# Token convolution with normalisation, self-attention and a feed-forward block

A Trainium2 kernel in raw Bass, and a series of changes to it. Each change is traced through the code, then its result is given.

The kernel handles eight batches: a five-tap token convolution with ReLU, channel normalisation, layer-normalised self-attention, and a feed-forward stage of `hidden`, `gelu` and `project`, whose result `finish` adds to a residual. The tensor engine does the transposes and products into PSUM, the scalar engine evaluates `Exp` and `Gelu` and copies, the vector engine does statistics, subtractions and final sums, GPSIMD splits values and adds residuals, and the sync queue loads and stores. Values are split into a high and a low part so that products keep their precision. In the last stage the buffers `g`, `g_hi`, `g_lo`, `u_sb` and `o` exist twice and alternate by batch. Each engine runs its own queue, and counting semaphores such as `f_mm`, `g_ok`, `u_mm` and `ll_t_ok` order the engines against each other.

## The inputs

The reference program's inputs, by name, type and shape:

~~~text
x: float32 [8, 750, 80]
L0_tok_W: float32 [128, 400]
L0_tok_b: float32 [128]
L0_tok_gamma: float32 [128]
L0_tok_beta: float32 [128]
L0_ffn_fc1_w: float32 [512, 128]
L0_ffn_fc1_b: float32 [512]
L0_ffn_fc2_w: float32 [64, 512]
L0_ffn_fc2_b: float32 [64]
~~~

## The kernel

This version passes the check below. Parts that the changes do not touch are left out, as marked.

~~~python
import concourse.bass as bass
from concourse import mybir
from contextlib import ExitStack
FP32 = mybir.dt.float32
F32R = mybir.dt.float32r
FP16 = mybir.dt.float16
ALU = mybir.AluOpType
ACT = mybir.ActivationFunctionType
B, L, D = 8, 750, 80
TAPS = 5
C = 128
HID = 512
T = L - (TAPS - 1)
NP = T // 2
P = 128
EPS = 1e-5
NB = -(-NP // P)
NT = 2 * NB
ROWS = [min(P, NP - P * j) for j in range(NB)]
NPE = NP + 1
TPAD = NP + P * NB
ZW = 2 * NPE + P
PF = 2 * D
PB = PF - P
SPAN = 3
NPX = L // 2
XROWS = [min(P, NPX - P * j) for j in range(NB)]
XW = P + SPAN * PB
WPAD = D + P + SPAN * PF
X_DMAS = 5
KC = HID // P
CH = C // 2
RSQRT_STEPS = 10
LN_STEPS = 5 + RSQRT_STEPS
WARM_START = 9
WARM_NORM, WARM_Z = 12, 18
WHOLE = 2
SHIFT = -64.0
def tower_kernel(nc, x, tok_w, tok_b, tok_gamma, tok_beta, fc1_w, fc1_b, fc2_w, fc2_b, consts, out):
    ctx = ExitStack()
    with ctx:
        def sb(name, shape, dt=FP32):
            return ctx.enter_context(nc.sbuf_tensor(name, shape, dt))
        def ps(name, shape, dt=FP32):
            return ctx.enter_context(nc.psum_tensor(name, shape, dt))
        def sem(name):
            return ctx.enter_context(nc.semaphore(name))
        warm = sb("warm", [P, 512], FP16)
        cst = sb("cst", [P, 2 * P])
        interp2, dup = cst[:, 0:P], cst[:, P:2 * P]
        ident = sb("ident", [P, P])[:, :]
        ident16 = sb("ident16", [P, P], FP16)
# ... lines 53 to 56 left out
        beta_c = sb("beta_c", [P, 1])
        fc1_rows = sb("fc1_rows", [P, KC, C])
        fc1_bias = sb("fc1_bias", [P, KC])
        fc2_rows = sb("fc2_rows", [CH, HID])
        fc2_bias = sb("fc2_bias", [P, 1])
# ... lines 62 to 66 left out
        fc1_lo = sb("fc1_lo", [P, HID], F32R)
        fc2_hl = sb("fc2_hl", [P, KC, 2, CH], F32R)
        xin = [sb(f"xin{u}", [P, NB, XW]) for u in range(2)]
        xa_hi = [sb(f"xa_hi{u}", [P, NPX + 1], F32R) for u in range(2)]
# ... lines 71 to 170 left out
        off_ok = sem("off_ok")
        ln_step = sem("ln_step")
        z_ok, z_hi_ok, z_lo_ok = sem("z_ok"), sem("z_hi_ok"), sem("z_lo_ok")
        z_tr = sem("z_tr")
        zt_hi_ok, zt_lo_ok = sem("zt_hi_ok"), sem("zt_lo_ok")
        s_mm = sem("s_mm")
        e_ok = sem("e_ok")
        o_mm = sem("o_mm")
        rden_ok, h2_ok, n_ok = sem("rden_ok"), sem("h2_ok"), sem("n_ok")
        q_ok, ll2_ok, ll_hi_ok, ll_lo_ok = sem("q_ok"), sem("ll2_ok"), sem("ll_hi_ok"), sem("ll_lo_ok")
        r_ok = sem("r_ok")
        ll_tr = sem("ll_tr")
        ll_t_ok = sem("ll_t_ok")
        f_mm = sem("f_mm")
        g_ok = sem("g_ok")
        g_hi_dve, g_hi_act = sem("g_hi_dve"), sem("g_hi_act")
        g_lo_dve, g_lo_pool = sem("g_lo_dve"), sem("g_lo_pool")
        u_mm, u_ok, d_mm, o_ok = sem("u_mm"), sem("u_ok"), sem("d_mm"), sem("o_ok")
        block = ctx.enter_context(nc.Block())
        x_v = x.rearrange("b (p two) d -> b p (two d)", two=2)
        out_v = out.rearrange("b (p two) c -> b p (two c)", two=2)
        FULL = P * (NB - 1)
        def tile_cols(i):
            return (i // NB) * NP + (i % NB) * P
        def split_count(b, k):
            return (KC - 1) * b + k + 1 + (1 if b > WHOLE else 0)
        def last_count(b):
            return b + 1 if b < WHOLE else b
        @block.sync
        def _(sp):
            def load_x(b, u):
                sp.dma_start(xin[u][:, 0:NB - 1, 0:PF], x_v[b, 0:FULL, :].rearrange("(j p) n -> p j n", p=P))\
                  .then_inc(x_in[u], 16)
                sp.dma_start(xin[u][0:XROWS[-1], NB - 1, 0:PF], x_v[b, FULL:NPX, :]).then_inc(x_in[u], 16)
                for s in range(1, SPAN):
                    sp.dma_start(xin[u][:, 0:NB - 1, P + s * PB:P + (s + 1) * PB],
                                 x_v[b, s:s + FULL, P:PF].rearrange("(j p) n -> p j n", p=P)).then_inc(x_in[u], 16)
                at = x_v[b, FULL + 1:FULL + 2, P:PF].offset
                sp.dma_start(xin[u][0:ROWS[-1], NB - 1, PF:XW].rearrange("p (s n) -> p s n", n=PB),
                             bass.AP(tensor=x.tensor, offset=at, ap=[[PF, ROWS[-1]], [PF, SPAN - 1], [1, PB]]))\
                  .then_inc(x_in[u], 16)
            load_x(0, 0)
            load_x(1, 1)
            sp.dma_start(bias_c[:, :], tok_b.rearrange("(p a) -> p a", a=1)).then_inc(bias_in, 16)
            sp.wait_ge(x_tr, 1)
            load_x(2, 0)
            sp.dma_start(cst[:, :], consts[:, 0:2 * P]).then_inc(cst_in, 16)
            sp.dma_start(fc1_rows[:, :, :], fc1_w.rearrange("(k p) c -> p k c", p=P)).then_inc(fc_in, 16)
            sp.dma_start(fc2_rows[:, :], fc2_w).then_inc(fc_in, 16)
            sp.wait_ge(x_tr, 2)
            load_x(3, 1)
            for col, src in ((gamma_c, tok_gamma), (beta_c, tok_beta)):
                sp.dma_start(col[:, :], src.rearrange("(p a) -> p a", a=1)).then_inc(col_in, 16)
            for k in range(KC):
                sp.dma_start(fc1_bias[:, k:k + 1], fc1_b[P * k:P * k + P].rearrange("(p a) -> p a", a=1))\
                  .then_inc(col_in, 16)
            sp.dma_start(fc2_bias[0:CH, :], fc2_b.rearrange("(p a) -> p a", a=1)).then_inc(col_in, 16)
            with sp.Fori(2, B // 2) as i:
                for u in range(2):
                    sp.wait_ge(x_tr, 2 * i + u - 1)
                    load_x(2 * i + u, u)
            def store(b, u, turn):
                sp.wait_ge(o_ok, b + 1)
                sp.dma_start(out_v[b, 0:FULL, :].rearrange("(j p) n -> p j n", p=P),
                             o[u][:, 0:NB - 1, :, :].rearrange("p j t c -> p j (t c)"))\
                  .then_inc(out_done[u], 16)
                sp.dma_start(out_v[b, FULL:NP, :],
                             o[u][0:ROWS[-1], NB - 1, :, :].rearrange("p t c -> p (t c)"))\
                  .then_inc(out_done[u], 16)
            with sp.Fori(0, B // 2) as i:
                for u in range(2):
                    store(2 * i + u, u, i)
            for u in range(2):
                sp.wait_ge(out_done[u], 32 * (B // 2))
        @block.gpsimd
        def _(pool):
            pool.memset(shift_c[:, :], SHIFT).then_inc(cleared, 1)
            pool.memset(wpad[:, 0:D], 0.0)
            pool.memset(wpad[:, D + TAPS * D:], 0.0).then_inc(cleared, 1)
            for u in range(2):
                pool.memset(xa_hi[u][:, NPX:NPX + 1].bitcast(FP32), 0.0)
                pool.memset(xa_lo[u][:, NPX:NPX + 1].bitcast(FP32), 0.0)
                pool.memset(xb_hi[u][:, NP:NPE].bitcast(FP32), 0.0)
                pool.memset(xb_lo[u][:, NP:NPE].bitcast(FP32), 0.0)
            pool.memset(y[:, B * T:], 0.0)
            pool.memset(zt_hi[:, 2 * NPE:], 0.0)
            pool.memset(zt_lo[:, 2 * NPE:], 0.0)
            pool.memset(e[:, :, T:], 1.0)
            pool.memset(u_sb[0][:, NPE:], 0.0)
            pool.memset(u_sb[1][:, NPE:], 0.0).then_inc(r_ok, 1)
            for u in range(2):
                pool.memset(z[u][:, :, C:C + 1], 1.0).then_inc(cleared, 1)
            pool.wait_ge(folded_ok, 1)
            pool.tensor_tensor(fc2_hl[:, :, 1, :], fc2_raw.rearrange("p (k c) -> p k c", c=CH),
                               fc2_hl[:, :, 0, :].bitcast(FP32), ALU.subtract)
            pool.tensor_tensor(fc1_lo[:, :], fc1_raw, fc1_hi[:, :].bitcast(FP32), ALU.subtract)\
                .then_inc(fold_ok, 1)
            def residual(b):
                pool.wait_ge(n_ok, b + 1)
                pool.tensor_tensor(r[:, b, :, :].rearrange("p t c -> p (t c)"),
                                   h2[:, :, :].rearrange("p t c -> p (t c)"),
                                   n[:, :, :].rearrange("p t c -> p (t c)"), ALU.add).then_inc(r_ok, 1)
            with pool.Fori(0, B - 1) as b:
                residual(b)
            def split_g(b, u):
                if not (isinstance(b, int) and b < 2):
                    pool.wait_ge(u_mm, b - 1)
                for k in range(KC if b == WHOLE else KC - 1):
                    pool.wait_ge(g_hi_act, split_count(b, k))
                    pool.tensor_tensor(g_lo[u][:, k, :], g[u][:, k, :],
                                       g_hi[u][:, k, :].bitcast(FP32), ALU.subtract).then_inc(g_lo_pool, 1)
            for b in range(B):
                split_g(b, b % 2)
                if b == 5:
                    residual(B - 1)
        @block.tensor
        def _(pe):
            def keep_warm(products):
                for _ in range(products):
                    nc.tensor.matmul(warm_ps, warm[:, 0:P], warm[:, :], start=True, stop=True)
            def transpose_w(par):
                off = D * (1 - par)
                for s in range(SPAN):
                    nc.tensor.transpose(wt_ps[:, par, s, :], wpad[:, off + PF * s:off + PF * s + P], ident)
                if par == 0:
                    pe.wait_ge(wb_ok, 1)
                nc.tensor.transpose(wt_ps[0:SPAN * PB, par, SPAN, :],
                                    wb[:, par, :, :].rearrange("p s n -> p (s n)"), ident).then_inc(wt_tr, 1)
            def transpose_x(b, u, turn):
                pe.wait_ge(x_in[u], 16 * X_DMAS * (turn + 1))
                if not (isinstance(b, int) and b == 0):
                    pe.wait_ge(x_lo_ok, b)
                for j in range(NB):
                    last = nc.tensor.transpose(xa_ps[:, P * j:P * j + XROWS[j]], xin[u][0:XROWS[j], j, 0:P],
                                               ident[0:XROWS[j], 0:XROWS[j]])
                if isinstance(b, int) and b == 0:
                    last.then_inc(xa0_tr, 1)
                for j in range(NB):
                    last = nc.tensor.transpose(xb_ps[:, P * j:P * j + ROWS[j]], xin[u][0:ROWS[j], j, P:XW],
                                               ident[0:ROWS[j], 0:ROWS[j]])
                last.then_inc(x_tr, 1)
            def context_products(b, u):
                for par in range(2):
                    if not (isinstance(b, int) and b == 0):
                        pe.wait_ge(y_ok, 2 * b - 1 + par)
                    k = 0
# ... lines 317 to 365 left out
            pe.wait_ge(fct_ok, 1)
            nc.tensor.matmul(fold_ps, interp2, fc1_t[:, :], start=True, stop=True).then_inc(fold_mm, 1)
            def start_attention():
                pe.wait_ge(y_ok, 2 * B)
                keep_warm(WARM_NORM)
                pe.wait_ge(x_lo_ok, B)
                for par in range(2):
                    if par == 0:
                        pe.wait_ge(h_ch_ok, 1)
                    else:
                        pe.wait_ge(h_ch_odd_ok, 1)
                    for j in range(NB):
                        at = par * NP + P * j
                        last = nc.tensor.transpose(h0_ps[:, par, j, :], h_ch[:, at:at + P], ident)
                    last.then_inc(h_even_tr if par == 0 else h_tr, 1)
                keep_warm(WARM_Z)
                pe.wait_ge(ident16_ok, 1)
                pe.wait_ge(h_ok, 1)
                pe.wait_ge(folded_ok, 1)
                for part, zs in enumerate((z_hi, z_lo)):
                    for par in range(2):
                        if part == 0:
                            pe.wait_ge(z_hi_ok if par == 0 else z_hi_odd_ok, 1)
                        else:
                            pe.wait_ge(z_lo_even_ok if par == 0 else z_lo_ok, 1)
                        for j in range(NB):
                            rows = min(P, NPE - P * j)
                            last = nc.tensor.transpose(zt0_ps[part][par][:, P * j:P * j + rows],
                                                       zs[0:rows, NB * par + j, :],
                                                       ident16[0:rows, 0:rows])
                        last.then_inc(z_even_tr if par == 0 else z_tr, 1)
            def transpose_h(b):
                pe.wait_ge(h_ch_ok, b + 1)
                pe.wait_ge(zt_hi_ok, b)
                pe.wait_ge(zt_lo_ok, b)
                if not (isinstance(b, int) and b == 1):
                    pe.wait_ge(ll_t_ok, b - 1)
                for i in range(NT):
                    at = tile_cols(i)
                    last = nc.tensor.transpose(h_ps[:, i, :], h_ch[:, at:at + P], ident)
                last.then_inc(h_tr, 1)
            def transpose_z(b):
                pe.wait_ge(z_hi_ok, b + 1)
                for part, zs in enumerate((z_hi, z_lo)):
                    if part:
                        pe.wait_ge(z_lo_ok, b + 1)
                    for i in range(NT):
                        par, j = i // NB, i % NB
                        rows = min(P, NPE - P * j)
                        at = par * NPE + P * j
                        last = nc.tensor.transpose(zt_ps[:, part, at:at + rows], zs[0:rows, i, :],
                                                   ident16[0:rows, 0:rows])
                    last.then_inc(z_tr, 1)
            def transpose_ll(b, dst):
                pe.wait_ge(ll_lo_ok, b + 1)
                for j in range(NB):
                    rows = min(P, NPE - P * j)
                    last = nc.tensor.transpose(dst[:, P * j:P * j + rows],
                                               ll_hl[0:rows, j, :, :].rearrange("p a c -> p (a c)").bitcast(FP32),
                                               ident[0:rows, 0:rows])
                last.then_inc(ll_tr, 1)
            def scores(b, i):
                at = (i // NB) * NPE + (i % NB) * P
                if not (isinstance(b, int) and b == 0 and i < 2):
                    pe.wait_ge(e_ok, NT * b + i - 1)
                for par in range(2):
                    cols = slice(par * NPE, par * NPE + NP)
                    dst = s_ps[:, i % 2, par, 0:NP]
                    nc.tensor.matmul(dst, zt_hi[:, at:at + P], zt_hi[:, cols], start=True, stop=False)
                    nc.tensor.matmul(dst, zt_hi[:, at:at + P], zt_lo[:, cols], start=False, stop=False)
                    last = nc.tensor.matmul(dst, zt_lo[:, at:at + P], zt_hi[:, cols], start=False, stop=True)
                last.then_inc(s_mm, 1)
            def attend(b, zu, i):
                par, j = i // NB, i % NB
                if j == 0:
                    if isinstance(b, int) and b == 0:
                        pe.wait_ge(y_ok, 2 * B)
                    else:
                        pe.wait_ge(h2_ok, 2 * b - 1 + par)
                for k in range(NT):
                    if i == 0:
                        pe.wait_ge(e_ok, NT * b + k + 1)
                    rows = ROWS[k % NB]
                    last = nc.tensor.matmul(o_ps[:, par, j * (C + 1):(j + 1) * (C + 1)],
                                            e[0:rows, k, tile_cols(i):tile_cols(i) + P],
                                            z[zu][0:rows, k, :], start=(k == 0), stop=(k == NT - 1))
                if j == NB - 1:
                    last.then_inc(o_mm, 1)
            def hidden(b):
                pe.wait_ge(ll_t_ok, b + 2)
                for k in range(KC):
                    if isinstance(b, int) and b == 0:
                        pe.wait_ge(e_ok, B * NT)
                    else:
                        pe.wait_ge(g_ok, KC * b - (KC - 1) + k)
                    rhs = ll_t[:, b, :]
                    nc.tensor.matmul(f_ps[:, k, 0:NPE], fc1_hi[:, P * k:P * k + P], rhs, start=True, stop=False)
                    nc.tensor.matmul(f_ps[:, k, 0:NPE], fc1_lo[:, P * k:P * k + P], rhs, start=False, stop=True)\
                      .then_inc(f_mm, 1)
            def project(b, u):
                if isinstance(b, int) and b < 2:
                    pe.wait_ge(ll_t_ok, B)
                else:
                    pe.wait_ge(u_ok, b - 1)
                for k in range(KC):
                    if k == KC - 1 and b != WHOLE:
                        pe.wait_ge(g_hi_dve, last_count(b))
                    else:
                        pe.wait_ge(g_hi_act, split_count(b, k))
                    lhs = fc2_hl[:, k, :, :].rearrange("p a c -> p (a c)")
                    nc.tensor.matmul(u_ps[:, u, 0:NPE], lhs, g_hi[u][:, k, :], start=(k == 0), stop=False)
                    if k == KC - 1 and b != WHOLE:
                        pe.wait_ge(g_lo_dve, last_count(b))
                    else:
                        pe.wait_ge(g_lo_pool, split_count(b, k))
                    last = nc.tensor.matmul(u_ps[:, u, 0:NPE], lhs, g_lo[u][:, k, :], start=False, stop=(k == KC - 1))
                last.then_inc(u_mm, 1)
            def attention(b, u, first=False, last=False):
                pe.wait_ge(zt_hi_ok, b + 1)
                pe.wait_ge(zt_lo_ok, b + 1)
                scores(b, 0)
                scores(b, 1)
                if not last:
                    transpose_h(b + 1)
                for i in range(2, NT):
                    scores(b, i)
                attend(b, u, 0)
                attend(b, u, 1)
                if last:
                    pe.wait_ge(fold_ok, 1)
                    hidden(0)
                attend(b, u, 2)
                if last:
                    transpose_ll(b - 1, ll_ps)
                attend(b, u, 3)
                if last:
                    hidden(1)
                else:
                    pe.wait_ge(h_ok, b + 2)
                    transpose_z(b + 1)
                attend(b, u, 4)
                if last:
                    project(0, 0)
                    hidden(2)
                elif not first:
                    pe.wait_ge(zt_hi_ok, b + 2)
                    transpose_ll(b - 1, ll_ps)
                attend(b, u, 5)
            start_attention()
            attention(0, 0, first=True)
            with pe.Fori(0, B // 2 - 1) as i:
                attention(2 * i + 1, 1)
                attention(2 * i + 2, 0)
            attention(B - 1, 1, last=True)
            def spread(b, u):
                pe.wait_ge(u_ok, b + 1)
                if isinstance(b, int) and b == 0:
                    pe.wait_ge(h2_ok, 2 * B)
                elif b > 1:
                    pe.wait_ge(o_ok, b - 1)
                for j in range(NB):
                    last = nc.tensor.matmul(d_ps[:, u, C * j:C * j + C], u_sb[u][:, P * j:P * j + P], dup,
                                            start=True, stop=True)
                last.then_inc(d_mm, 1)
            project(1, 1)
            hidden(3)
            spread(0, 0)
            project(2, 0)
            hidden(4)
            spread(1, 1)
            project(3, 1)
            spread(2, 0)
            hidden(5)
            project(4, 0)
            hidden(6)
            pe.wait_ge(o_ok, 2)
            transpose_ll(B - 1, ll_last_ps)
            project(5, 1)
            pe.wait_ge(ll_t_ok, B + 1)
            spread(3, 1)
            spread(4, 0)
            hidden(7)
            project(6, 0)
            spread(5, 1)
            project(7, 1)
            spread(6, 0)
            spread(7, 1)
        @block.scalar
        def _(act):
            act.dma_start(ident, consts[:, 2 * P:3 * P]).then_inc(ident_in, 16)
            act.dma_start(wpad[:, D:D + TAPS * D], tok_w).then_inc(w_in, 16)
            act.wait_ge(cleared, 1)
            nc.scalar.activation(bn_half[:, :], shift_c[:, :], ACT.Exp).then_inc(table_ok, 1)
            nc.scalar.activation(ln_off[:, 0:1], shift_c[:, :], ACT.Copy).then_inc(ll_t_ok, 1)
            def weights_hi(par):
                act.wait_ge(wt_tr, par + 1)
                nc.scalar.activation(w_hi[:, par, 0:SPAN, :], wt_ps[:, par, 0:SPAN, :], ACT.Copy)
                nc.scalar.activation(w_hi[0:SPAN * PB, par, SPAN, :], wt_ps[0:SPAN * PB, par, SPAN, :], ACT.Copy)\
                  .then_inc(w_hi_ok, 1)
            def frames_hi(b, u):
                if isinstance(b, int) and b == 0:
                    act.wait_ge(xa0_tr, 1)
                    nc.scalar.activation(xa_hi[u][:, 0:NPX], xa_ps, ACT.Copy).then_inc(xa0_hi_ok, 1)
                    act.wait_ge(x_tr, 1)
                else:
                    act.wait_ge(x_tr, b + 1)
                    if not (isinstance(b, int) and b == 1):
                        act.wait_ge(y_mm, 2 * b - 2)
                    nc.scalar.activation(xa_hi[u][:, 0:NPX], xa_ps, ACT.Copy)
                nc.scalar.activation(xb_hi[u][:, 0:NP], xb_ps, ACT.Copy).then_inc(x_hi_ok, 1)
            def relu(b):
                for par in range(2):
                    act.wait_ge(y_mm, 2 * b + par + 1)
                    nc.scalar.activation(y[:, bass.ds(b * T + par * NP, NP)], y_ps[:, par, 0:NP], ACT.Relu,
                                         bias=bias_c[:, :]).then_inc(y_ok, 1)
# ... lines 581 to 591 left out
            relu(B - 1)
            nc.scalar.activation(ident16[:, :], ident, ACT.Copy).then_inc(ident16_ok, 1)
            act.wait_ge(col_in, 16 * (3 + KC))
            act.wait_ge(fct_tr, 1)
            nc.scalar.activation(fc1_t[:, :], fc1t_ps, ACT.Copy).then_inc(fct_ok, 1)
            nc.scalar.activation(fc2_hl[:, :, 0, :], fc2t_ps.rearrange("p (k c) -> p k c", c=CH), ACT.Copy)
            nc.scalar.activation(fc2_raw, fc2t_ps, ACT.Copy)
            act.wait_ge(fold_mm, 1)
            nc.scalar.activation(fc1_hi[:, :], fold_ps, ACT.Copy)
            nc.scalar.activation(fc1_raw, fold_ps, ACT.Copy).then_inc(folded_ok, 1)
            def normalise_channels(b):
                act.wait_ge(h_tr, b)
                nc.scalar.activation(h_ch[:, :], y[:, bass.ds(b * T, TPAD)], ACT.Identity,
                                     bias=bn_shift[:, :], scale=bn_scale[:, :]).then_inc(h_ch_ok, 1)
            def copy_h(b, u):
                act.wait_ge(h_tr, b + 1)
                if not (isinstance(b, int) and b < 2):
                    act.wait_ge(h2_ok, 2 * b - 2)
                nc.scalar.activation(h[u][:, :, :], h_ps, ACT.Copy).then_inc(h_ok, 1)
            def exponentials(b, i):
                act.wait_ge(s_mm, NT * b + i + 1)
                if i == 0 and not (isinstance(b, int) and b == 0):
                    act.wait_ge(o_mm, 2 * b)
                nc.scalar.activation(e[:, i, 0:T].rearrange("p (a n) -> p a n", a=2), s_ps[:, i % 2, :, 0:NP],
                                     ACT.Exp, bias=shift_c[:, :]).then_inc(e_ok, 1)
            def copy_zt_hi(b):
                act.wait_ge(z_tr, 2 * b + 1)
                if not (isinstance(b, int) and b == 0):
                    act.wait_ge(s_mm, NT * b)
                nc.scalar.activation(zt_hi[:, 0:2 * NPE], zt_ps[:, 0, 0:2 * NPE], ACT.Copy).then_inc(zt_hi_ok, 1)
            def second_norm(b):
                act.wait_ge(off_ok, b + 1)
                act.wait_ge(r_ok, b + 1)
                for i in range(NT):
                    last = nc.scalar.activation(n[:, i, :], h2[:, i, :], ACT.Identity,
                                                bias=ln_off[:, i:i + 1], scale=ln_rstd[:, i:i + 1])
                last.then_inc(n_ok, 1)
            def copy_ll(b, src):
                act.wait_ge(ll_tr, b + 2)
                nc.scalar.activation(ll_t[:, b, :], src, ACT.Copy).then_inc(ll_t_ok, 1)
            def attention(b, u, first=False, last=False):
                exponentials(b, 0)
                exponentials(b, 1)
                if not last:
                    copy_h(b + 1, 1 - u)
                for i in range(2, NT):
                    exponentials(b, i)
                if not last and not (isinstance(b, int) and b == B - 2):
                    normalise_channels(b + 2)
                if not first:
                    second_norm(b - 1)
                if not last:
                    copy_zt_hi(b + 1)
                if last:
                    gelu(0, 0)
                if not first:
                    copy_ll(b - 1, ll_ps)
                if last:
                    gelu(1, 1)
            def gelu(b, u):
                for k in range(KC):
                    act.wait_ge(f_mm, KC * b + k + 1)
                    if k == 0 and b >= 2:
                        act.wait_ge(g_lo_dve, last_count(b - 2))
                        act.wait_ge(g_lo_pool, split_count(b - 1, -1))
                    nc.scalar.activation(g[u][:, k, :], f_ps[:, k, 0:NPE], ACT.Gelu,
                                         bias=fc1_bias[:, k:k + 1]).then_inc(g_ok, 1)
                    if k == 1 and not (isinstance(b, int) and b < 2):
                        act.wait_ge(u_mm, b - 1)
                    if k > 0:
                        act.wait_ge(g_ok, KC * b + k)
                        nc.scalar.activation(g_hi[u][:, k - 1, :], g[u][:, k - 1, :], ACT.Copy)\
                          .then_inc(g_hi_act, 1)
                if b == WHOLE:
                    act.wait_ge(g_ok, KC * b + KC)
                    nc.scalar.activation(g_hi[u][:, KC - 1, :], g[u][:, KC - 1, :], ACT.Copy)\
                      .then_inc(g_hi_act, 1)
            def start_attention():
                act.wait_ge(bn_ok, 2)
                nc.scalar.activation(h_ch[:, 0:NB * P], y[:, 0:NB * P], ACT.Identity,
                                     bias=bn_shift[:, :], scale=bn_scale[:, :]).then_inc(h_ch_ok, 1)
                for par in range(2):
                    if par == 0:
                        act.wait_ge(st_even_ok, 1)
                    else:
                        act.wait_ge(st2_ok, 1)
                    last = nc.scalar.activation(h[0][:, NB * par:NB * par + NB, :], h0_ps[:, par, :, :], ACT.Copy)
                last.then_inc(h_ok, 1)
                normalise_channels(1)
                act.wait_ge(h_ok, 1)
                act.wait_ge(off0_ok, 1)
                for i in range(NB, NT):
                    last = nc.scalar.activation(z[0][:, i, 0:C], h[0][:, i, :], ACT.Identity,
                                                bias=ln_off[:, i:i + 1], scale=ln_rstd[:, NT + i:NT + i + 1])
                last.then_inc(z_odd_ok, 1)
                act.wait_ge(z_odd_ok, 1)
                nc.scalar.activation(z_hi[:, NB:NT, :], z[0][:, NB:NT, 0:C], ACT.Copy).then_inc(z_hi_odd_ok, 1)
                act.wait_ge(z_even_tr, 1)
                nc.scalar.activation(zt_hi[:, 0:NPE], zt0_ps[0][0], ACT.Copy)
                act.wait_ge(z_tr, 1)
                nc.scalar.activation(zt_hi[:, NPE:2 * NPE], zt0_ps[0][1], ACT.Copy).then_inc(zt_hi_ok, 1)
            start_attention()
            attention(0, 0, first=True)
            with act.Fori(0, B // 2 - 2) as i:
                attention(2 * i + 1, 1)
# ... lines 697 to 699 left out
            attention(B - 1, 1, last=True)
            gelu(2, 0)
            gelu(3, 1)
            gelu(4, 0)
# ... lines 704 to 709 left out
        def _(dve):
# ... lines 711 to 719 left out
            def frames_lo(b, u):
                if isinstance(b, int) and b == 0:
                    dve.wait_ge(xa0_hi_ok, 1)
                else:
                    dve.wait_ge(x_hi_ok, b + 1)
                nc.vector.tensor_tensor(xa_lo[u][:, 0:NPX], xa_ps, xa_hi[u][:, 0:NPX].bitcast(FP32), ALU.subtract)
                if isinstance(b, int) and b == 0:
                    dve.wait_ge(x_hi_ok, 1)
                nc.vector.tensor_tensor(xb_lo[u][:, 0:NP], xb_ps, xb_hi[u][:, 0:NP].bitcast(FP32), ALU.subtract)\
                  .then_inc(x_lo_ok, 1)
            def channel_stats(b):
                for par in range(2):
                    dve.wait_ge(y_ok, 2 * b + par + 1)
                    nc.vector.bn_stats(bn[:, bass.ds(2 * b + par, 1), :].rearrange("p a s -> p (a s)"),
                                       y[:, bass.ds(b * T + par * NP, NP)]).then_inc(y_st, 1)
            def weights_lo(par):
                dve.wait_ge(w_hi_ok, par + 1)
                nc.vector.tensor_tensor(w_lo[:, par, 0:SPAN, :], wt_ps[:, par, 0:SPAN, :],
                                        w_hi[:, par, 0:SPAN, :].bitcast(FP32), ALU.subtract)
                nc.vector.tensor_tensor(w_lo[0:SPAN * PB, par, SPAN, :], wt_ps[0:SPAN * PB, par, SPAN, :],
                                        w_hi[0:SPAN * PB, par, SPAN, :].bitcast(FP32), ALU.subtract)\
                  .then_inc(w_lo_ok, 1)
# ... lines 742 to 754 left out
            def link(instruction):
                nonlocal at
                at = at + 1
                instruction.then_inc(bn_step, 1)
                dve.wait_ge(bn_step, at)
            dve.wait_ge(y_st, 2 * B)
            dve.wait_ge(table_ok, 1)
            dve.wait_ge(col_in, 16 * (3 + KC))
            mean, var = bn_mv[:, 0:1], bn_mv[:, 1:2]
            yk = [bn_y[:, k:k + 1] for k in range(8)]
# ... lines 765 to 781 left out
            def rsqrt(out, v, y, scale, done, at):
                def link(instruction):
                    nonlocal at
                    at = at + 1
                    instruction.then_inc(done, 1)
                    dve.wait_ge(done, at)
# ... lines 788 to 798 left out
                link(nc.vector.scalar_tensor_tensor(out, y[6], 1.875 * scale, y[3], ALU.add, ALU.mult))
            def add_attention(b, u):
                for par in range(2):
                    dve.wait_ge(o_mm, 2 * b + par + 1)
# ... lines 803 to 816 left out
            def first_stats(b, u):
                dve.wait_ge(h_ok, b + 1)
                for i in range(NT):
                    last = nc.vector.bn_stats(ln[:, NT + i, :], h[u][:, i, :])
                last.then_inc(st2_ok, 1)
# ... lines 822 to 839 left out
            def second_offsets():
                nc.vector.scalar_tensor_tensor(ln_off[:, :], ln_mean[:, 0:NT], -1.0, ln_rstd[:, 0:NT],
                                               ALU.mult, ALU.mult).then_inc(off_ok, 1)
# ... lines 843 to 869 left out
            def copy_zt_lo(b):
                if not (isinstance(b, int) and b == 0):
                    dve.wait_ge(s_mm, NT * b)
                dve.wait_ge(z_tr, 2 * b + 2)
                nc.vector.tensor_copy(zt_lo[:, 0:2 * NPE], zt_ps[:, 1, 0:2 * NPE]).then_inc(zt_lo_ok, 1)
            def attention(b, u, first=False, last=False):
                if not first:
                    add_attention(b - 1, 1 - u)
                if not last:
                    first_stats(b + 1, 1 - u)
                layer_norms(NT if first else 0, NT if last else 2 * NT, b + 1, 2 * b + 2 if not last else 2 * B - 1)
                if not first:
                    second_offsets()
                if not last:
                    first_norm(b + 1, 1 - u)
                if not first:
                    band(b - 1)
                if not last:
                    copy_zt_lo(b + 1)
            def start_attention():
                nc.vector.tensor_scalar(h_ch[:, NB * P:], y[:, NB * P:TPAD], bn_scale[:, :], bn_shift[:, :],
                                        ALU.mult, ALU.add).then_inc(h_ch_odd_ok, 1)
                for par in range(2):
                    dve.wait_ge(h_even_tr if par == 0 else h_tr, 1)
                    for j in range(NB):
                        last = nc.vector.bn_stats(ln[:, NT + NB * par + j, :], h0_ps[:, par, j, :])
                    last.then_inc(st_even_ok if par == 0 else st2_ok, 1)
                layer_norms(NT, 2 * NT, 0, 1)
                nc.vector.scalar_tensor_tensor(ln_off[:, :], ln_mean[:, NT:], -1.0, ln_rstd[:, NT:],
                                               ALU.mult, ALU.mult).then_inc(off0_ok, 1)
                dve.wait_ge(h_ok, 1)
                for i in range(NB):
                    last = nc.vector.tensor_scalar(z[0][:, i, 0:C], h[0][:, i, :], ln_mean[:, NT + i:NT + i + 1],
                                                   ln_rstd[:, NT + i:NT + i + 1], ALU.subtract, ALU.mult)
                last.then_inc(z_ok, 1)
                dve.wait_ge(z_ok, 1)
                nc.vector.tensor_copy(z_hi[:, 0:NB, :], z[0][:, 0:NB, 0:C]).then_inc(z_hi_ok, 1)
                dve.wait_ge(z_hi_ok, 1)
                nc.vector.tensor_tensor(z_lo[:, 0:NB, :], z[0][:, 0:NB, 0:C], z_hi[:, 0:NB, :], ALU.subtract)\
                  .then_inc(z_lo_even_ok, 1)
                dve.wait_ge(z_hi_odd_ok, 1)
                nc.vector.tensor_tensor(z_lo[:, NB:NT, :], z[0][:, NB:NT, 0:C], z_hi[:, NB:NT, :], ALU.subtract)\
                  .then_inc(z_lo_ok, 1)
                dve.wait_ge(z_even_tr, 2)
                nc.vector.tensor_copy(zt_lo[:, 0:NPE], zt0_ps[1][0])
                dve.wait_ge(z_tr, 2)
                nc.vector.tensor_copy(zt_lo[:, NPE:2 * NPE], zt0_ps[1][1]).then_inc(zt_lo_ok, 1)
            dve.wait_ge(bn_ok, 2)
            start_attention()
            attention(0, 0, first=True)
            with dve.Fori(0, B // 2 - 1) as i:
                attention(2 * i + 1, 1)
                attention(2 * i + 2, 0)
            attention(B - 1, 1, last=True)
            def split_g(b, u):
                if not (isinstance(b, int) and b < 2):
                    dve.wait_ge(u_mm, b - 1)
                dve.wait_ge(g_ok, KC * b + KC)
                k = KC - 1
                nc.vector.tensor_copy(g_hi[u][:, k, :], g[u][:, k, :]).then_inc(g_hi_dve, 1)
                dve.wait_ge(g_hi_dve, last_count(b))
                nc.vector.tensor_tensor(g_lo[u][:, k, :], g[u][:, k, :], g_hi[u][:, k, :].bitcast(FP32),
                                        ALU.subtract).then_inc(g_lo_dve, 1)
            def band_change(b, u):
                dve.wait_ge(u_mm, b + 1)
                if not (isinstance(b, int) and b < 2):
                    dve.wait_ge(d_mm, b - 1)
                dve.wait_ge(ll_t_ok, b + 2)
                nc.vector.scalar_tensor_tensor(u_sb[u][:, 0:NPE], u_ps[:, u, 0:NPE], fc2_bias[:, :],
                                               ll_t[:, b, :].bitcast(FP32), ALU.add, ALU.subtract)\
                  .then_inc(u_ok, 1)
            def finish(b, u):
                dve.wait_ge(d_mm, b + 1)
                dve.wait_ge(r_ok, b + 2)
                if b >= 2:
                    dve.wait_ge(out_done[u], 32 * (b // 2))
                dv = d_ps[:, u, 0:NB * C].rearrange("p (j c) -> p j c", c=C)
                rv = r[:, b, :, :]
                for par in range(2):
                    last = nc.vector.tensor_tensor(o[u][:, :, par, :], dv, rv[:, NB * par:NB * par + NB, :],
                                                   ALU.add)
                last.then_inc(o_ok, 1)
            split_g(0, 0)
            split_g(1, 1)
            band_change(0, 0)
            add_attention(B - 1, 1)
            layer_norms(0, NT, B + 1, 2 * B)
            second_offsets()
            band_change(1, 1)
            split_g(3, 1)
            finish(0, 0)
            band_change(2, 0)
            finish(1, 1)
            split_g(4, 0)
            band_change(3, 1)
            finish(2, 0)
            band(B - 1)
            split_g(5, 1)
            band_change(4, 0)
            finish(3, 1)
            split_g(6, 0)
            band_change(5, 1)
            finish(4, 0)
            split_g(7, 1)
            band_change(6, 0)
            finish(5, 1)
            band_change(7, 1)
            finish(6, 0)
            finish(7, 1)
_INS = ['x', 'L0_tok_W', 'L0_tok_b', 'L0_tok_gamma', 'L0_tok_beta', 'L0_ffn_fc1_w', 'L0_ffn_fc1_b',
        'L0_ffn_fc2_w', 'L0_ffn_fc2_b']
def _shape_constants():
    import numpy as np
    pos = np.linspace(0.0, 1.0, C, dtype=np.float32) * np.float32(CH - 1)
    i0 = np.clip(np.floor(pos).astype(np.int32), 0, CH - 2)
    w = pos - i0.astype(np.float32)
    a = np.zeros((C, CH), np.float32)
    a[np.arange(C), i0] += np.float32(1.0) - w
    a[np.arange(C), i0 + 1] += w
    half = np.zeros((CH, C), np.float32)
    half[np.arange(C) // 2, np.arange(C)] = 0.5
    return np.concatenate([a, a, np.concatenate([half, half], 0), np.eye(P, dtype=np.float32)], 1)
def kernel(**inputs):
    import numpy as _np
# ... lines 994 to 1001 left out
    for name, a in arrays.items():
        args.append(nc.dram_tensor(name, a.shape, _mybir.dt.from_np(a.dtype), kind="ExternalInput").ap())
    args.append(nc.dram_tensor("out", (B, T, C), _mybir.dt.float32, kind="ExternalOutput").ap())
# ... lines 1005 to 1008 left out
~~~

## The check

Each version is built for the chip and then run in the instruction-level simulator with its race detector on. The run must end, and the outputs must be finite and agree with the reference within bounds. A version can fail by a data race (a PSUM bank conflict among them), a semaphore race, a deadlock, NaN or inf, wrong values, a read of memory that it has not written, or a refusal by the build. The simulator fills memory that was never written with NaN and refuses most reads of bytes that still belong to an earlier tile.

## Change 1, to the kernel above

~~~diff
--- before.py
+++ after.py
@@ -527,6 +527,8 @@
                     last = nc.tensor.matmul(d_ps[:, u, C * j:C * j + C], u_sb[u][:, P * j:P * j + P], dup,
                                             start=True, stop=True)
                 last.then_inc(d_mm, 1)
+            hidden(2)
+            project(0, 0)
             project(1, 1)
             hidden(3)
             spread(0, 0)
@@ -537,12 +539,12 @@
             spread(2, 0)
             hidden(5)
             project(4, 0)
-            hidden(6)
             pe.wait_ge(o_ok, 2)
             transpose_ll(B - 1, ll_last_ps)
-            project(5, 1)
+            hidden(6)
             pe.wait_ge(ll_t_ok, B + 1)
             spread(3, 1)
+            project(5, 1)
             spread(4, 0)
             hidden(7)
             project(6, 0)
~~~

The change adds calls of `hidden(2)` and `project(0, 0)` on the tensor queue ahead of `project(1, 1)`, and moves `hidden(6)` behind `transpose_ll(B - 1, ll_last_ps)` and `project(5, 1)` behind `spread(3, 1)`. Two things are to be checked: whether each `f_mm` count awaited in `gelu` stands for that batch's own products in `f_ps`, and whether each `u_mm` count awaited elsewhere stands for the `project` it names.

Each `hidden` call adds KC = 4 to `f_mm`, and `gelu(b, u)` waits for `KC * b + k + 1`. `hidden(2)` now stands twice on the tensor queue. The call behind the first `project(0, 0)` gives counts 9 to 12, and the added call gives 13 to 16. Chunk 0 of `gelu(2, 0)` waits for 9, so the first call releases it. Its waits for `g_lo_dve` at 1 and `g_lo_pool` at 3 were already conditions of the first `project(0, 0)`.

The added call's first matmul waits for `g_ok` at 5, which is chunk 0 of `gelu(1, 1)`; chunk 0 of `gelu(2, 0)` would bring 9. So the tensor engine rewrites `f_ps[:, 0, 0:NPE]` unordered against the scalar engine's read of it. The Trainium skill's PSUM page says that two engines on one bank and quadrant at once collide.

`project(0, 0)` also runs twice, so `u_mm` is 2 before `project(1, 1)` and releases `band_change(1, 1)` early. That second fault stands behind the added `hidden(2)` on the tensor queue, so the collision on `f_ps` is met first.

Verdict: it fails with a data race.

Result: the version failed with a data race.

~~~text
PsumBankConflict: PSUM bank conflict (core 0): Activation READ(bank03) and the earlier PE WRITE(bank03) both use PSUM bank 0, partitions 0-31, and nothing orders them: the earlier instruction is PE instruction #1070 and engine Activation is only synchronized with PE instructions through #1057. Two engines may not access one 2048-byte PSUM bank within the same 32-partition quadrant at the same time, reads included and whether or not their bytes overlap (here partitions 0-127 on PE and 0-127 on Activation): the bank is one single-ported RAM per partition and the hardware does not arbitrate. On trn2 the NEFF runs to completion and NRT reports TRAINIUM_NC_ERROR_TYPE_PSUM_COLLISION (NRT_EXEC_COMPLETED_WITH_ERR, code 1004), a colliding read can return corrupted data and a colliding Activation or DVE write is mostly dropped; measured for every pairing of a PE write, an Activation read or write and a DVE read or write in one block, clean across quadrants and across banks. Order the two with a semaphore wait, or put them on different banks. (neuron-cc's scheduler fences such pairs, in a pass concourse does not run; Tile serializes the accesses to each PSUM bank.)
[cut]
~~~

## Change 2, to the kernel above

This one passes the check and is taken as given; a later change starts from it.

~~~diff
--- before.py
+++ after.py
@@ -644,16 +644,15 @@
                     copy_zt_hi(b + 1)
                 if last:
                     gelu(0, 0)
+                    gelu(1, 1)
                 if not first:
                     copy_ll(b - 1, ll_ps)
-                if last:
-                    gelu(1, 1)
             def gelu(b, u):
                 for k in range(KC):
                     act.wait_ge(f_mm, KC * b + k + 1)
-                    if k == 0 and b >= 2:
-                        act.wait_ge(g_lo_dve, last_count(b - 2))
-                        act.wait_ge(g_lo_pool, split_count(b - 1, -1))
+                    if k == 0 and not (isinstance(b, int) and b < 2):
+                        act.wait_ge(g_lo_dve, b - 1)
+                        act.wait_ge(g_lo_pool, (KC - 1) * (b - 1))
                     nc.scalar.activation(g[u][:, k, :], f_ps[:, k, 0:NPE], ACT.Gelu,
                                          bias=fc1_bias[:, k:k + 1]).then_inc(g_ok, 1)
                     if k == 1 and not (isinstance(b, int) and b < 2):
~~~

## Change 3, to the kernel above

~~~diff
--- before.py
+++ after.py
@@ -506,7 +506,6 @@
                 attend(b, u, 4)
                 if last:
                     project(0, 0)
-                    hidden(2)
                 elif not first:
                     pe.wait_ge(zt_hi_ok, b + 2)
                     transpose_ll(b - 1, ll_ps)
@@ -527,6 +526,7 @@
                     last = nc.tensor.matmul(d_ps[:, u, C * j:C * j + C], u_sb[u][:, P * j:P * j + P], dup,
                                             start=True, stop=True)
                 last.then_inc(d_mm, 1)
+            hidden(2)
             project(1, 1)
             hidden(3)
             spread(0, 0)
~~~

The change moves `hidden(2)` on the tensor queue from behind `project(0, 0)` in the last `attention` to the place just before `project(1, 1)`, after `attend(b, u, 5)`. Two things are to be checked: whether every wait of `project(0, 0)` can be met before `hidden(2)` is issued, and whether `hidden(2)` overwrites each part of `f_ps` only after `gelu(1, 1)` has read it.

`project(0, 0)` waits for `ll_t_ok` at B = 8, for `g_hi_act` and `g_lo_pool` at `split_count(0, k)` = 1, 2, 3, and for `g_hi_dve` and `g_lo_dve` at `last_count(0)` = 1. The set-up activation and `copy_ll` of batches 0 to 6 make the 8. The splits come from `gelu(0, 0)`, whose `f_mm` counts 1 to 4 come from `hidden(0)`. That call and `transpose_ll(6, ll_ps)` stand ahead of `project(0, 0)` on the tensor queue, and `hidden(2)` stood behind it before the move too. So no wait of `project(0, 0)` asks for `hidden(2)`.

At its new place `hidden(2)` waits per chunk for `KC * b - (KC - 1) + k`, that is `g_ok` at 5, 6, 7, 8. `gelu(1, 1)` brings 5 + k with the activation that reads `f_ps[:, k, 0:NPE]`, and its `f_mm` counts 5 to 8 come from `hidden(1)`. Each chunk is therefore overwritten after its read. `attend(7, 1, 5)`, now in between, has no wait, since j = 2. `hidden(2)` remains the third call, so its `f_mm` counts are still the 9 to 12 that `gelu(2, 0)` awaits.

Verdict: it passes the check.

Result: the version passed the check.

## Change 4, on top of change 2

~~~diff
--- before.py
+++ after.py
@@ -183,8 +183,8 @@
         ll_t_ok = sem("ll_t_ok")
         f_mm = sem("f_mm")
         g_ok = sem("g_ok")
-        g_hi_dve, g_hi_act = sem("g_hi_dve"), sem("g_hi_act")
-        g_lo_dve, g_lo_pool = sem("g_lo_dve"), sem("g_lo_pool")
+        g_hi_last, g_hi_act = sem("g_hi_last"), sem("g_hi_act")
+        g_lo_last, g_lo_pool = sem("g_lo_last"), sem("g_lo_pool")
         u_mm, u_ok, d_mm, o_ok = sem("u_mm"), sem("u_ok"), sem("d_mm"), sem("o_ok")
         block = ctx.enter_context(nc.Block())
         x_v = x.rearrange("b (p two) d -> b p (two d)", two=2)
@@ -192,10 +192,6 @@
         FULL = P * (NB - 1)
         def tile_cols(i):
             return (i // NB) * NP + (i % NB) * P
-        def split_count(b, k):
-            return (KC - 1) * b + k + 1 + (1 if b > WHOLE else 0)
-        def last_count(b):
-            return b + 1 if b < WHOLE else b
         @block.sync
         def _(sp):
             def load_x(b, u):
@@ -276,9 +272,12 @@
                 if not (isinstance(b, int) and b < 2):
                     pool.wait_ge(u_mm, b - 1)
                 for k in range(KC if b == WHOLE else KC - 1):
-                    pool.wait_ge(g_hi_act, split_count(b, k))
-                    pool.tensor_tensor(g_lo[u][:, k, :], g[u][:, k, :],
-                                       g_hi[u][:, k, :].bitcast(FP32), ALU.subtract).then_inc(g_lo_pool, 1)
+                    if k < KC - 1:
+                        pool.wait_ge(g_hi_act, (KC - 1) * b + k + 1)
+                    else:
+                        pool.wait_ge(g_hi_last, b + 1)
+                    pool.tensor_tensor(g_lo[u][:, k, :], g[u][:, k, :], g_hi[u][:, k, :].bitcast(FP32),
+                                       ALU.subtract).then_inc(g_lo_pool if k < KC - 1 else g_lo_last, 1)
             for b in range(B):
                 split_g(b, b % 2)
                 if b == 5:
@@ -468,16 +467,16 @@
                 else:
                     pe.wait_ge(u_ok, b - 1)
                 for k in range(KC):
-                    if k == KC - 1 and b != WHOLE:
-                        pe.wait_ge(g_hi_dve, last_count(b))
+                    if k == KC - 1:
+                        pe.wait_ge(g_hi_last, b + 1)
                     else:
-                        pe.wait_ge(g_hi_act, split_count(b, k))
+                        pe.wait_ge(g_hi_act, (KC - 1) * b + k + 1)
                     lhs = fc2_hl[:, k, :, :].rearrange("p a c -> p (a c)")
                     nc.tensor.matmul(u_ps[:, u, 0:NPE], lhs, g_hi[u][:, k, :], start=(k == 0), stop=False)
-                    if k == KC - 1 and b != WHOLE:
-                        pe.wait_ge(g_lo_dve, last_count(b))
+                    if k == KC - 1:
+                        pe.wait_ge(g_lo_last, b + 1)
                     else:
-                        pe.wait_ge(g_lo_pool, split_count(b, k))
+                        pe.wait_ge(g_lo_pool, (KC - 1) * b + k + 1)
                     last = nc.tensor.matmul(u_ps[:, u, 0:NPE], lhs, g_lo[u][:, k, :], start=False, stop=(k == KC - 1))
                 last.then_inc(u_mm, 1)
             def attention(b, u, first=False, last=False):
@@ -506,7 +505,6 @@
                 attend(b, u, 4)
                 if last:
                     project(0, 0)
-                    hidden(2)
                 elif not first:
                     pe.wait_ge(zt_hi_ok, b + 2)
                     transpose_ll(b - 1, ll_ps)
@@ -527,6 +525,7 @@
                     last = nc.tensor.matmul(d_ps[:, u, C * j:C * j + C], u_sb[u][:, P * j:P * j + P], dup,
                                             start=True, stop=True)
                 last.then_inc(d_mm, 1)
+            hidden(2)
             project(1, 1)
             hidden(3)
             spread(0, 0)
@@ -644,14 +643,15 @@
                     copy_zt_hi(b + 1)
                 if last:
                     gelu(0, 0)
-                    gelu(1, 1)
                 if not first:
                     copy_ll(b - 1, ll_ps)
+                if last:
+                    gelu(1, 1)
             def gelu(b, u):
                 for k in range(KC):
                     act.wait_ge(f_mm, KC * b + k + 1)
                     if k == 0 and not (isinstance(b, int) and b < 2):
-                        act.wait_ge(g_lo_dve, b - 1)
+                        act.wait_ge(g_lo_last, b - 1)
                         act.wait_ge(g_lo_pool, (KC - 1) * (b - 1))
                     nc.scalar.activation(g[u][:, k, :], f_ps[:, k, 0:NPE], ACT.Gelu,
                                          bias=fc1_bias[:, k:k + 1]).then_inc(g_ok, 1)
@@ -664,7 +664,7 @@
                 if b == WHOLE:
                     act.wait_ge(g_ok, KC * b + KC)
                     nc.scalar.activation(g_hi[u][:, KC - 1, :], g[u][:, KC - 1, :], ACT.Copy)\
-                      .then_inc(g_hi_act, 1)
+                      .then_inc(g_hi_last, 1)
             def start_attention():
                 act.wait_ge(bn_ok, 2)
                 nc.scalar.activation(h_ch[:, 0:NB * P], y[:, 0:NB * P], ACT.Identity,
@@ -925,10 +925,10 @@
                     dve.wait_ge(u_mm, b - 1)
                 dve.wait_ge(g_ok, KC * b + KC)
                 k = KC - 1
-                nc.vector.tensor_copy(g_hi[u][:, k, :], g[u][:, k, :]).then_inc(g_hi_dve, 1)
-                dve.wait_ge(g_hi_dve, last_count(b))
+                nc.vector.tensor_copy(g_hi[u][:, k, :], g[u][:, k, :]).then_inc(g_hi_last, 1)
+                dve.wait_ge(g_hi_last, b + 1)
                 nc.vector.tensor_tensor(g_lo[u][:, k, :], g[u][:, k, :], g_hi[u][:, k, :].bitcast(FP32),
-                                        ALU.subtract).then_inc(g_lo_dve, 1)
+                                        ALU.subtract).then_inc(g_lo_last, 1)
             def band_change(b, u):
                 dve.wait_ge(u_mm, b + 1)
                 if not (isinstance(b, int) and b < 2):
~~~

The change counts the last chunk's splits of all batches on `g_hi_last` and `g_lo_last`, whichever engine does them, moves `hidden(2)` before `project(1, 1)`, and puts `gelu(1, 1)` back behind `copy_ll`. Two things are to be checked: whether `g_hi_last` increments from ACT and DVE are forced into batch order, and whether `g_lo_last` increments from Pool and DVE are forced into batch order.

`split_g(1, 1)` on the vector queue waits for `g_ok` at 8, copies chunk 3 into `g_hi[1]`, and runs `dve.wait_ge(g_hi_last, b + 1)` at 2, meant for that copy. The scalar engine adds batch 2's count at the end of `gelu(2, 0)`. That call waits for `f_mm` at 9 to 12, `g_lo_last` at 1, `g_lo_pool` at 3, `u_mm` at 1 and its own `g_ok`. `hidden(2)` stands ahead of `project(1, 1)` and needs `g_ok` only up to 8; the counts of 1 belong to batch 0. None of these follows `split_g(1, 1)`, so batch 0's copy plus the scalar increment can meet the vector wait at 2. The subtraction may then read `g_hi[1]` under its own copy; the Trainium skill's VectorE page says same-engine order does not protect such a read.

Pool adds batch 2 to `g_lo_last` after `g_hi_last` reaches 3, unordered against the vector subtraction of batch 1, so `project(1, 1)`'s wait at 2 is ambiguous as well. This second fault needs the scalar increment first, so the race on `g_hi_last` is met before it.

Verdict: it fails with a semaphore race.

Result: the version failed with a semaphore race.

~~~text
SemaphoreRace: Activation (I-1763) increments semaphore 168:g_hi_last from 2 to 3 and is not ordered after DVE (I-2439)'s wait for it >= 2, which can be met by DVE (I-2437) (incremented it to 2) and also by this update: on hardware the wait may pass after either.
~~~
